# A change to a kernel

A Trainium2 kernel in raw Bass. Each change is traced through the code before it is run; then its result is given, and at the end why.

## The inputs

The reference program's inputs, by name, type and shape:

~~~text
x: float32 [32, 128, 128]
ctx_1024: float32 [32, 77, 128]
mask_BxSxS2_ik0: int32 [32, 128, 77]
mask_1x1xSxS2_ik0: int32 [1, 1, 128, 77]
L0_xattn_Wq: float32 [128, 1024]
L0_xattn_Wk: float32 [128, 1024]
L0_xattn_Wv: float32 [128, 1024]
L0_xattn_Wo: float32 [1024, 128]
L0_ffn_kernel: float32 [128, 128]
L0_ffn_bias: float32 [128]
L0_ffn_a: float32 [128, 16]
L0_ffn_b: float32 [16, 128]
L1_xattn_Wq_w: float32 [128, 128]
L1_xattn_Wq_b: float32 [128]
L1_xattn_Wk_w: float32 [128, 128]
L1_xattn_Wk_b: float32 [128]
L1_xattn_Wv_w: float32 [128, 128]
L1_xattn_Wv_b: float32 [128]
L1_xattn_Wo_w: float32 [128, 128]
L1_xattn_Wo_b: float32 [128]
L1_ffn_w_gate: float32 [512, 128]
L1_ffn_w_up: float32 [512, 128]
L1_ffn_w_down: float32 [128, 512]
~~~

## The kernel

This version passes the check below. Parts that the changes do not touch are left out, as marked.

~~~python
import math
from contextlib import ExitStack
import numpy as np
import concourse.bass as bass
from concourse import mybir
ALU = mybir.AluOpType
ACT = mybir.ActivationFunctionType
F32 = mybir.dt.float32
BF16 = mybir.dt.bfloat16
F32R = mybir.dt.float32r
I32 = mybir.dt.int32
AX = mybir.AxisListType.X
R_ADD = bass.bass_isa.ReduceOp.add
R_MAX = bass.bass_isa.ReduceOp.max
B, S, D, KL = 32, 128, 128, 77
PAIRS = B // 2
# ... lines 17 to 19 left out
FF = 512
# ... lines 21 to 28 left out
def constants():
# ... lines 30 to 48 left out
    rows = np.arange(128)
    blk = (rows[:, None] // DK1 % 8 == np.arange(8)[None, :]).astype(np.float32)
    half = (rows[:, None] // 64 == np.arange(2)[None, :]).astype(np.float32)
    eighth = ((rows[:, None] // RPAD == np.arange(8)[None, :]) & (rows[:, None] % RPAD < KR)).astype(np.float32)
    return {
        "c_rope": rope, "c_id": np.eye(128, dtype=np.float32), "c_idb": bits(np.eye(128)),
        "c_fold0": bits(fold0), "c_fold1": bits(fold1),
        "c_blocks": np.concatenate([blk, half, eighth], 1),
# ... lines 57 to 64 left out
class Steps:
    def __init__(self, engine, sem):
        self.engine, self.sem, self.n, self.base = engine, sem, 0, 0
# ... lines 68 to 70 left out
    def wait(self):
        self.engine.wait_ge(self.sem, self.base + self.n)
# ... lines 73 to 75 left out
    def enter(self, i, first, per):
        self.before, self.per = self.n, per
        self.base, self.n = i * per + (self.before - first * per), 0
    def leave(self, turns):
        assert self.n == self.per, (self.n, self.per)
        self.base, self.n = 0, self.before + self.per * turns
# ... lines 82 to 103 left out
class FfnWeights:
# ... lines 105 to 132 left out
    def turn(self, pe, bank):
        tensor, ident = self.nc.tensor, self.t["ident"]
        pe.wait_ge(self.row_max, 1)
        tensor.transpose(bank[:, 0:D], self.w_max[:].broadcast_to([D, D]), ident[:])
        tensor.transpose(bank[0:16, D:2 * D], self.t["f0"]["lora_a"][:], ident[:]).then_inc(self.turned, 1)
# ... lines 138 to 141 left out
class Layer1Start:
# ... lines 143 to 180 left out
    def rows(self, dve, steps, p):
        dve.wait_ge(self.rstd_ready, p + 1)
        dve.wait_ge(self.turned, p)
        for j in range(2):
            last = self.nc.vector.tensor_scalar(self.xhat[:, j, :], self.t["x"][:, 2 * p + j, :], self.mv[:, j, 0:1],
                                                self.rstd[:, j:j + 1], ALU.subtract, ALU.mult)
            if j == 0:
                steps.did(last)
        last.then_inc(self.xhat_ready, 1)
    def bias(self, pool, p, bias, ready):
        pool.wait_ge(*ready)
        pool.wait_ge(self.xhat_ready, p + 1)
        rows = self.t["x"][:, bass.ds(2 * p, 2), :]
        self.nc.gpsimd.tensor_tensor(rows, rows, bias[:].broadcast_to([S, 2, D]), ALU.add).then_inc(self.bias_added, 1)
class LastFfnFront:
    G = 4
    def __init__(self, nc, ctx, t):
        sb = lambda name, shape, dt: ctx.enter_context(nc.sbuf_tensor("f1_" + name, shape, dt))
        sem = lambda name: ctx.enter_context(nc.semaphore("f1_" + name))
        G, NC = self.G, FF // 128
# ... lines 201 to 206 left out
        self.st6, self.mv = sb("st6", [S, G, 6], F32), sb("mv", [S, G, 2], F32)
        self.var, self.rstd = sb("var", [S, G], F32), sb("rstd", [S, G, 1], F32)
        self.xhat = sb("xhat", [S, G, D], F32)
        self.x_max, self.step, self.x_scale = sb("x_max", [S, G], F32), sb("step", [S, G], F32), sb("x_scale", [S, G, 1], F32)
        self.x_step, self.g_step, self.u_step = (sb(n, [S, B], F32) for n in ("x_step", "g_step", "u_step"))
        self.xt = sb("xt", [S, G, D], F32)
        self.magic_set, self.w_sums, self.w_means, self.means_read, self.w_quant, self.w_turned, self.w_ready = (
            sem(n) for n in ("magic_set", "w_sums", "w_means", "means_read", "w_quant", "w_turned", "w_ready"))
        self.stats_ready, self.rstd_ready, self.scale_ready, self.xt_ready, self.x_turned, self.xqT_ready, self.steps_ready = (
            sem(n) for n in ("stats_ready", "rstd_ready", "scale_ready", "xt_ready", "x_turned", "xqT_ready", "steps_ready"))
# ... lines 217 to 247 left out
    def turn_weight(self, pe, n, bank):
        pe.wait_ge(self.w_quant, n + 1)
        pe.wait_ge(self.w_ready, n)
        for c in range(FF // 128):
            last = self.nc.tensor.transpose(bank[:].bitcast(BF16)[:, 128 * c:128 * c + 128], self.w_q[n][:, c, :],
                                            self.t["identb"][:])
        last.then_inc(self.w_turned, 1)
    def copy_weight(self, act, n, bank):
        act.wait_ge(self.w_turned, n + 1)
        self.nc.scalar.copy(self.wT[n][:], bank[:].bitcast(BF16)[:, 0:FF].rearrange("p (c d) -> p c d", d=128)).then_inc(
            self.w_ready, 1)
    def gather(self, steps, g, some):
        for j in some:
            steps.did(self.nc.vector.bn_stats(self.st6[:, j, :], self.t["x"][:, self.G * g + j, :]))
    def aggregate(self, steps):
        vector = self.nc.vector
        steps.wait()
        steps.did(vector.memset(self.var[:], EPS))
        for j in range(self.G):
            steps.did(vector.bn_aggr(self.mv[:, j, :], self.st6[:, j, :]))
    def variances(self, steps):
        vector = self.nc.vector
        steps.wait()
        vector.tensor_scalar(self.var[:], self.mv[:, :, 1], EPS, None, ALU.add).then_inc(self.stats_ready, 1)
    def inverse_deviation(self, pool, g):
        pool.wait_ge(self.stats_ready, g + 1)
        self.nc.gpsimd.tensor_tensor(self.rstd[:, :, 0], self.var[:], self.t["minus_half"][:, 0:self.G], ALU.pow).then_inc(
# ... lines 275 to 280 stand in the diff
    def row_maxima(self, steps):
        steps.wait()
        steps.did(self.nc.vector.tensor_reduce(self.x_max[:], self.xhat[:], AX, ALU.max, apply_absolute_value=True))
    def row_steps(self, steps, g):
        vector = self.nc.vector
        steps.wait()
        steps.link(vector.tensor_scalar(self.step[:], self.x_max[:], 1e-5, 1.0 / 127.0, ALU.max, ALU.mult))
        vector.reciprocal(self.x_scale[:, :, 0], self.step[:]).then_inc(self.scale_ready, 1)
        steps.did(vector.tensor_copy(self.x_step[:, bass.ds(self.G * g, self.G)], self.step[:]))
    def weighted_steps(self, steps, lo, hi):
        vector, part = self.nc.vector, slice(lo, hi)
        steps.wait()
        vector.tensor_scalar(self.g_step[:, part], self.x_step[:, part], self.w_mean[:, 0:1], None, ALU.mult)
        vector.tensor_scalar(self.u_step[:, part], self.x_step[:, part], self.w_mean[:, 1:2], None,
                             ALU.mult).then_inc(self.steps_ready, 1)
    def round_rows(self, act, g):
        act.wait_ge(self.scale_ready, g + 1)
        for j in range(self.G):
            last = self.nc.scalar.activation(self.xt[:, j, :], self.xhat[:, j, :], ACT.Identity, bias=self.plus_magic[:, 0, :],
                                             scale=self.x_scale[:, j, :])
        last.then_inc(self.xt_ready, 1)
    def rows(self, pe, g, bank):
        pe.wait_ge(self.xt_ready, g + 1)
        for j in range(self.G):
            last = self.nc.tensor.transpose(bank[:, S * j:S * j + S], self.xt[:, j, :], self.t["ident"][:])
        last.then_inc(self.x_turned, 1)
    def rows_in(self, act, g, bank):
        act.wait_ge(self.x_turned, g + 1)
        self.nc.scalar.activation(self.xqT[:, bass.ds(self.G * g, self.G), :], bank[:].rearrange("p (j s) -> p j s", s=S),
                                  ACT.Identity, bias=self.minus_magic[:, 0:1]).then_inc(self.xqT_ready, 1)
def layer0_attention(nc, ctx, t):
# ... lines 312 to 352 left out
    pa, ps, po = bank[0:2], bank[2:5], bank[5:8]
# ... lines 354 to 366 left out
    X_CHUNKS = 8
# ... lines 368 to 384 left out
    def pairs_loop(engine, slot, steps=None, per=0):
        for p in (0, 1):
            slot(2 * p, p, p % 2, 0, True)
            slot(2 * p + 1, p, p % 2, 1, True)
        with engine.Fori(1, PAIRS // 2 - 1) as i:
            if steps:
                steps.enter(i, 1, per)
            for half in range(2):
                p = 2 * i + half
                for j in range(2):
                    slot(4 * i + 2 * half + j, p, half, j, True)
        if steps:
            steps.leave(PAIRS // 2 - 2)
        for p in (PAIRS - 2, PAIRS - 1):
            for j in range(2):
                slot(2 * p + j, p, p % 2, j, p < PAIRS - 1)
    def more_pre(p):
        return not isinstance(p, int) or p + 2 < PAIRS
    def pair(p, n):
        return isinstance(p, int) and p == n
    def last_pair(p):
        return pair(p, PAIRS - 1)
    def a_count(p, task):
        return 6 * p + task[1] + 1 - task[0]
    def x_chunk(i):
        rows = slice(B // X_CHUNKS * i, B // X_CHUNKS * (i + 1))
        return x[:, rows, :], t["x_dram"][rows].rearrange("b s d -> s b d")
    def sync(sp, second):
# ... lines 413 to 425 left out
        def slot(b, p, P, j, more):
            if j == 0 and more:
                load_next(p, P)
        def load_next(p, P):
            if isinstance(p, int) and p + 2 >= PAIRS:
# ... lines 431 to 433 left out
        pairs_loop(sp, slot)
    def gpsimd(pool, second):
        steps = Steps(pool, pool_step)
# ... lines 437 to 466 left out
        def slot(b, p, P, j, more):
            if j == 0:
                if more:
                    for k in range(Q_GROUPS):
                        rope_turn(p + 1, 1 - P, k)
                if more_pre(p):
                    pre(p + 2)
            elif more:
                for k in range(2):
                    rope_keys(p + 1, 1 - P, k)
                if pair(p, PAIRS - 2):
                    t["start"].deviation(pool, 0)
        pairs_loop(pool, slot, steps, 12)
    def vector(dve, second):
        steps = Steps(dve, dve_step)
        def masks(p, P):
            dve.wait_ge(inputs_in[P], 32 * (p // 2) + 32 if isinstance(p, int) else (p - P) * 16 + 32)
# ... lines 484 to 507 left out
        def split_turned(p, P):
            dve.wait_ge(hi_ready, p + 1)
            nc.vector.tensor_tensor(xT_lo[:], pa[0][:, 0:2 * S], xT_hi[:].bitcast(F32), ALU.subtract).then_inc(a_free[0], 1)
            nc.vector.tensor_tensor(ctxT_lo[P][:], ctxT[:], ctxT_hi[P][:].bitcast(F32), ALU.subtract).then_inc(ctx_ready, 1)
        def rope_queries(p, P, k):
# ... lines 513 to 516 left out
            pv = pa[bk][:]
# ... lines 518 to 522 left out
        def rope_keys(p, P, k):
# ... lines 524 to 527 left out
            pv = pa[bk][:, 0:n * KL]
# ... lines 529 to 533 left out
        def rope_last_keys(p, P):
# ... lines 535 to 538 left out
            pv = pa[bk][:, 0:n * KL]
            view = lambda a: a[:, 0:n * KL].rearrange("p (n s) -> p n s", s=KL)
            steps.link(nc.vector.tensor_tensor(view(k_turned[0]), view(pa[bk]),
                                               rope[:, 3:4, 0:KL].broadcast_to([128, n, KL]), ALU.mult))
            steps.did(nc.vector.tensor_tensor(view(pa[bk]), view(pa[bk]),
# ... lines 544 to 548 left out
        def maxima(b, P, j):
            for m in range(3):
# ... lines 551 to 553 left out
                if m < 2:
                    rows = am[P][:, j, first:first + 2 * n - 1:2]
                else:
                    rows = am[P][:, j, first:first + 4].rearrange("p (i e) -> p e i", e=2)
                nc.vector.tensor_reduce(rows, ps[bk][:, 0:n * KL].rearrange("p (h k) -> p h k", k=KL),
# ... lines 559 to 598 left out
        def slot(b, p, P, j, more):
            first = isinstance(b, int) and b == 0
            if j == 0:
                if last_pair(p):
                    t["start"].rows(dve, steps, 0)
                    t["ffn_weights"].quantise(dve, steps, pa[0])
# ... lines 605 to 609 left out
                if last_pair(p):
                    t["ffn_weights"].add_lora(dve, steps, pa[0])
# ... lines 612 to 620 left out
                if more_pre(p):
                    statistics(p + 2)
                    masks(p + 2, P)
            else:
# ... lines 625 to 627 left out
                if more_pre(p):
# ... lines 629 to 637 left out
                if pair(p, PAIRS - 2):
# ... lines 639 to 641 left out
                if pair(p, PAIRS - 2):
                    t["ffn_weights"].row_maxima(dve)
                    t["start"].masks(dve, steps)
                if more_pre(p):
                    split_turned(p + 2, P)
        pairs_loop(dve, slot, steps, 46)
        next(second)
        residual(B - 1)
    def scalar(act, second):
        def transposed(p, P):
            act.wait_ge(a_full[0], a_count(p, TURN) + 1)
            nc.scalar.copy(ctxT[:], pa[0][:, 2 * S:2 * S + 2 * KL])
            nc.scalar.copy(ctxT_hi[P][:], pa[0][:, 2 * S:2 * S + 2 * KL])
            nc.scalar.copy(xT_hi[:], pa[0][:, 0:2 * S]).then_inc(hi_ready, 1)
        def values_in(p, P, v):
            bk = V_TASK[v][0]
            act.wait_ge(a_full[bk], a_count(p, V_TASK[v]) + 1)
            nc.scalar.copy(vs[P][:, v // 2, 8 * (v % 2):8 * (v % 2) + 8, 0:DK0],
                           pa[bk][0:KL, :].rearrange("p (h d) -> p h d", d=DK0)).then_inc(a_free[bk], 1)
# ... lines 661 to 701 left out
        def slot(b, p, P, j, more):
            first = isinstance(b, int) and b == 0
            if j == 0:
                exps(b, (0,))
                if not first:
                    turned_out(b - 1, 0)
                values_in(p, P, 3)
                exps(b, (1, 2, 3))
                if not first:
                    turned_out(b - 1, 1)
                if more:
                    cast_queries(p + 1, 1 - P, 0)
                    values_in(p + 1, 1 - P, 0)
                if last_pair(p):
                    next(second)
                fold_in(b + 1)
                if more:
                    cast_queries(p + 1, 1 - P, 1)
                    cast_queries(p + 1, 1 - P, 2)
            else:
                exps(b, (0, 1))
                turned_out(b - 1, 0)
                turned_out(b - 1, 1)
                exps(b, (2, 3))
                if more:
                    cast_queries(p + 1, 1 - P, 3)
                    for k in range(3):
                        cast_keys(p + 1, 1 - P, k)
                    values_in(p + 1, 1 - P, 1)
                    values_in(p + 1, 1 - P, 2)
                if more_pre(p):
                    transposed(p + 2, P)
                if more:
                    fold_in(b + 1)
                if last_pair(p):
                    next(second)
        pairs_loop(act, slot)
        turned_out(B - 1, 0)
        turned_out(B - 1, 1)
    def tensor(pe, second):
        def transposes(p, P):
            pe.wait_ge(xhat_ready, p + 1)
            pe.wait_ge(a_free[0], a_count(p, TURN))
            for j in range(2):
                nc.tensor.transpose(pa[0][:, j * S:(j + 1) * S], xhat[:, j, :], t["ident"][:])
            for j in range(2):
                last = nc.tensor.transpose(pa[0][:, 2 * S + j * KL:2 * S + (j + 1) * KL], ctx_in[P][:, j, :],
# ... lines 749 to 754 left out
        def project_queries(p, ks):
            for k in ks:
# ... lines 757 to 760 left out
                for i in range(2):
                    cols = slice(256 * k + 128 * i, 256 * k + 128 * i + 128)
                    last = split_product(pa[bk][:, 256 * i:256 * i + 256], wq_hi[:, cols], wq_lo[:, cols], xT_hi[:], xT_lo[:])
                last.then_inc(a_full[bk], 1)
        def project_keys(p, k):
# ... lines 766 to 768 left out
            for i in range(hi - lo):
                last = nc.tensor.matmul(pa[bk][:, 2 * KL * i:2 * KL * i + 2 * KL],
                                        wk[:, 128 * (lo + i):128 * (lo + i) + 128], ctxT[:], start=True, stop=True)
            last.then_inc(a_full[bk], 1)
        def project_values(p, P, v):
# ... lines 774 to 776 left out
            rows, cols = slice(KL * (v // 2), KL * (v // 2) + KL), slice(512 * (v % 2), 512 * (v % 2) + 512)
            split_product(pa[bk][0:KL, :], ctxT_hi[P][:, rows], ctxT_lo[P][:, rows], wv_hi[:, cols],
# ... lines 779 to 802 left out
        def scores(b, P, j, half):
            pair = (2 * half, 2 * half + 1)
            for g in pair:
                pe.wait_ge(s_free[ST_BANK[g]], ST_COUNT[g](b))
            for i in range(4):
                for g in pair:
# ... lines 809 to 812 left out
            for g in pair:
# ... lines 814 to 817 left out
        def values(b, P, j, r):
            for g in PV_GROUPS[r]:
                pe.wait_ge(s_free[ST_BANK[g]], ST_COUNT[g](b) + 1)
            if r == 2 and not (isinstance(b, int) and b == 0):
                pe.wait_ge(out_added, b)
            for i, h in enumerate(PV_HEADS[r]):
                for rows in HALVES:
                    last = nc.tensor.matmul(po[r][rows, VW * i:VW * (i + 1)], probs[:, PROBS_SLOT[h], rows], vs[P][:, j, h, :],
# ... lines 826 to 862 left out
        def slot(b, p, P, j, more):
            first = isinstance(b, int) and b == 0
            if j == 0:
# ... lines 866 to 868 left out
                if last_pair(p):
                    pe.wait_ge(a_free[0], 6 * PAIRS)
                    t["ffn_weights"].turn(pe, pa[0])
# ... lines 872 to 879 left out
                if last_pair(p):
                    t["ffn_weights"].lora(pe, pa[0])
# ... lines 882 to 890 left out
            else:
# ... lines 892 to 914 left out
                if more_pre(p):
# ... lines 916 to 920 left out
        pairs_loop(pe, slot)
        next(second)
        out_projection(B - 1)
    return dict(sync=sync, gpsimd=gpsimd, vector=vector, scalar=scalar, tensor=tensor)
def layer1_attention(nc, ctx, t):
# ... lines 926 to 960 left out
    m_full, fold_ready, maxima_ready, half_done = sem("m_full"), sem("fold_ready"), sem("maxima_ready"), sem("half_done")
    vals_ready = sem("vals_ready")
    keys_ready, cast_done = [sem(f"keys_ready{j}") for j in range(2)], [sem(f"cast_done{j}") for j in range(2)]
    o_full, o_free = [sem(f"o_full{i}") for i in range(2)], [sem(f"o_free{i}") for i in range(2)]
    dve_step, pool_step = sem("dve_step"), sem("pool_step")
    t["second_free"] = o_free
    f_xT_ready, f_product, f_done = (sem(n) for n in ("f_xT_ready", "f_product", "f_done"))
    pa, pm, px, pr, ps, po = bank[0], bank[1], bank[2:4], bank[4], bank[5:7], bank[7]
    first_free, first_added = t["first_free"], t["first_added"]
    SCORES = (ps[0][:], ps[1][:], pr[:, 256:512])
    TURNED, PROJECTED = po[:, 256:256 + S], po[:, 384:384 + D]
    MAXIMA = px[0][:].bitcast(BF16)[0:FOLD, 0:S]
    HALVES = (slice(0, S // 2), slice(S // 2, S))
# ... lines 974 to 993 stand in the diff
        return isinstance(p, int) and p == n
    def spread(engine, P, j):
        engine.tensor_tensor(
            keys[P][:, j, 0:512].rearrange("p (h k) -> p h k", k=KM),
            k1[:, j:j + 1, 0:KM].broadcast_to([D, 8, KM]),
            BLK.rearrange("p (h a) -> p h a", a=1).broadcast_to([D, 8, KM]), ALU.mult)
        return engine.tensor_tensor(
            keys[P][:, j, 512:640].rearrange("p (h k) -> p h k", k=RPAD)[:, :, 0:KR],
# ... lines 1002 to 1014 stand in the diff
        sp.wait_ge(masks_ready, 1)
        load(0, 0)
        load(1, 1)
        pairs_loop(sp, slot)
        yield
    def gpsimd(pool, third):
        steps = Steps(pool, pool_step)
        pool.wait_ge(masks_ready, 1)
        pool.wait_ge(t["first_scores"][0], 4 * (B - 2))
        for i in range(2):
            nc.gpsimd.memset(keys[i][:, :, 512:].rearrange("p j (h k) -> p j h k", k=RPAD)[:, :, :, KR:], 0.0).then_inc(setup, 1)
        nc.gpsimd.memset(ctx8[:], 0.0).then_inc(setup, 1)
        pool.wait_ge(setup, 3)
# ... lines 1028 to 1036 left out
        def out_bias(p):
            pool.wait_ge(setup, 3)
            pool.wait_ge(xhat_ready, p + 1)
            rows = x[:, bass.ds(2 * p, 2), :]
            nc.gpsimd.tensor_tensor(rows, rows, bo[:].broadcast_to([S, 2, D]), ALU.add).then_inc(bias_added, 1)
# ... lines 1042 to 1052 left out
                last = nc.gpsimd.tensor_tensor(
                    vals[P][:, j, 1, :, 0:DK1].rearrange("p (r h) d -> p r h d", r=2),
                    vtmp[:, j, 1, :].rearrange("p (r h d) -> p r h d", r=2, d=DK1),
                    EIGHTH.rearrange("p (a h b) -> p a h b", a=1, b=1).broadcast_to([128, 2, 8, DK1]), ALU.mult)
                last.then_inc(vals_ready, 1)
        def ffn_bias(p):
            start.bias(pool, p, bias0, (setup, 3))
        front.magic(pool)
        ffn_bias(0)
        start.deviation(pool, 1)
        deviation(0)
        out_bias(0)
        ffn_bias(1)
        spread_keys(0, 0)
# ... lines 1067 to 1082 stand in the diff
                out_bias(p + 2)
        pairs_loop(pool, slot, steps, 4)
        yield
    def vector(dve, third):
        steps = Steps(dve, dve_step)
        def statistics(p):
            dve.wait_ge(fold_set, 1)
            dve.wait_ge(f_done, p + 1)
            for j in range(2):
                steps.did(nc.vector.bn_stats(st6[:, j, :], x[:, 2 * p + j, :]))
            steps.wait()
            steps.did(nc.vector.memset(var[:], EPS))
            for j in range(2):
                steps.did(nc.vector.bn_aggr(mv[:, j, :], st6[:, j, :]))
# ... lines 1097 to 1107 left out
        def queries(p, P):
            dve.wait_ge(k_ready, p + 1)
            nc.vector.scalar_tensor_tensor(q1[P][:], pa[:, 0:2 * S].rearrange("p (j s) -> p j s", s=S), bq[:, 0:1],
# ... lines 1111 to 1128 left out
        def ffn_residual(p):
            dve.wait_ge(f_product, p + 1)
            dve.wait_ge(start.bias_added, p + 1)
            rows = x[:, bass.ds(2 * p, 2), :]
            nc.vector.tensor_tensor(rows, pm[:, 0:2 * D].rearrange("p (j d) -> p j d", d=D), rows, ALU.add).then_inc(f_done, 1)
        dve.wait_ge(mask_turned, 1)
        steps.did(nc.vector.tensor_copy(fold[:], pm[:].bitcast(BF16)[0:FOLD, 0:S]))
        steps.did(nc.vector.tensor_copy(kept_all[:], pm[:, 128:128 + 2 * S].rearrange("p (j s) -> p j s", s=S)))
        nc.vector.tensor_tensor(bo[:, 0, :], pm[:, 384:384 + D], bo[:, 0, :], ALU.add).then_inc(fold_set, 1)
        steps.wait()
        yield
        start.statistics(steps, 1)
        ffn_residual(0)
        statistics(0)
        yield
        normalised_rows(0)
        start.rows(dve, steps, 1)
        yield
        ffn_residual(1)
        statistics(1)
        queries(0, 0)
        yield
# ... lines 1151 to 1157 stand in the diff
            if not first:
                normalise(b - 1)
            if j == 0 and more_pre(p):
                start.rows(dve, steps, p + 2)
            if j == 1 and more_pre(p):
                ffn_residual(p + 2)
                statistics(p + 2)
            if turn(P, j, g, 0):
                front.gather(steps, g, (0, 1, 2))
            if turn(P, j, g, 1):
                front.gather(steps, g, (3,))
                front.aggregate(steps)
            if turn(P, j, g, 2):
# ... lines 1171 to 1177 stand in the diff
            if pair(p, 1) and j == 0:
                front.weight_steps(dve, steps, pm)
            if pair(p, PAIRS - 2):
                front.quantise_weight(steps, j)
# ... lines 1182 to 1188 stand in the diff
                front.variances(steps)
            if not first:
                dve.wait_ge(bias_added, p + j)
                residual(b - 1)
            if j == 0 or more:
                maxima(b + 1)
            if j == 0 and more:
                queries(p + 1, 1 - P)
        pairs_loop(dve, slot, steps, 56)
        normalise(B - 1)
        next(third)
        residual(B - 1)
    def scalar(act, third):
        def transposed(p, P):
            act.wait_ge(a_turned, p + 1)
            nc.scalar.copy(xT[:], pa[:, 0:2 * S])
            nc.scalar.copy(ctxT[:], pa[:, 2 * S:2 * S + 2 * KL]).then_inc(turned_in, 1)
# ... lines 1206 to 1210 left out
        def keys_in(p):
            act.wait_ge(qk_full, p + 1)
            act.wait_ge(keys_ready[1], p)
            nc.scalar.activation(k1[:], pa[:, 2 * S:2 * S + 2 * KL].rearrange("p (j k) -> p j k", k=KL), ACT.Identity,
                                 bias=bk[:, 0:1]).then_inc(k_ready, 1)
        def values_in(p):
            act.wait_ge(values_full, p + 1)
            act.wait_ge(vals_ready, 2 * p)
            nc.scalar.copy(vtmp[:].rearrange("p j m d -> p (j m d)"), pa[:]).then_inc(vals_in, 1)
# ... lines 1220 to 1237 left out
        def ffn_turned(p):
            act.wait_ge(start.turned, p + 1)
            act.wait_ge(f_product, p)
            nc.scalar.copy(f_xT[:], pm[:, 0:2 * S].rearrange("p (j s) -> p j s", s=S)).then_inc(f_xT_ready, 1)
        act.wait_ge(setup, 3)
        act.wait_ge(fold_set, 1)
        ffn_turned(0)
        yield
        transposed(0, 0)
        ffn_turned(1)
        keys_in(0)
        repeat_context(0)
        cast_queries(0, 0)
        cast_keys(0, 0, 0)
# ... lines 1252 to 1258 stand in the diff
                transposed(p + 1, 1 - P)
            if j == 1 and more:
                cast_keys(p + 1, 1 - P, 0)
            if not first:
                turned_out(b - 1)
            exps(b)
            if j == 0:
                if more_pre(p):
                    ffn_turned(p + 2)
                if more:
                    keys_in(p + 1)
                    repeat_context(p + 1)
                    cast_queries(p + 1, 1 - P)
# ... lines 1272 to 1281 stand in the diff
                front.copy_weight(act, 1 + j, pa)
        act.wait_ge(front.magic_set, 2)
        pairs_loop(act, slot)
        next(third)
        turned_out(B - 1)
    def tensor(pe, third):
        def transposes(p, P):
            pe.wait_ge(xhat_ready, p + 1)
            pe.wait_ge(inputs_in[P], 16 * (p // 2) + 16 if isinstance(p, int) else (p - P) * 8 + 16)
            pe.wait_ge(vals_in, p)
            for j in range(2):
                nc.tensor.transpose(pa[:, j * S:(j + 1) * S], xhat[:, j, :], t["ident"][:])
            for j in range(2):
                last = nc.tensor.transpose(pa[:, 2 * S + j * KL:2 * S + (j + 1) * KL], ctx_in[P][:, j, :],
                                           t["ident"][0:KL, 0:KL])
            last.then_inc(a_turned, 1)
        def queries_keys(p):
            pe.wait_ge(turned_in, p + 1)
            nc.tensor.matmul(pa[:, 0:2 * S], wq[:], xT[:], start=True, stop=True)
            nc.tensor.matmul(pa[:, 2 * S:2 * S + 2 * KL], wk[:], ctxT[:], start=True, stop=True).then_inc(qk_full, 1)
        def values_rows(p):
            pe.wait_ge(q_ready, p + 1)
            pe.wait_ge(ctx_repeated, p + 1)
            for j in range(2):
                nc.tensor.matmul(pa[:, 2 * j * D:(2 * j + 1) * D], ctx2[:, j, :, :], wv[:], start=True, stop=True)
                last = nc.tensor.matmul(pa[:, (2 * j + 1) * D:(2 * j + 2) * D], ctx8[:, j, :, :], wv[:],
# ... lines 1308 to 1338 left out
        def scores(b, P, j):
            for g in (2, 1, 0):
                pe.wait_ge(s_free[g], b)
            def score(g, i, half, tile, first):
                return nc.tensor.matmul(SCORES[g][:, i * S:(i + 1) * S], keys[P][FEATURES[half], j, 128 * tile:128 * tile + 128],
                                        q1[P][FEATURES[half], j, :], start=first, stop=False, skip_group_check=True)
# ... lines 1345 to 1360 left out
        def values(b, p, P, j):
            pe.wait_ge(vals_ready, 2 * p + 2)
            pe.wait_ge(o_free[1], 2 * b)
            if isinstance(b, int) and b == 0:
                pe.wait_ge(first_added, B)
            N = DK1 + 1
            for tile in range(8):
                if tile % 4 == 0:
                    pe.wait_ge(s_free[tile // 4], b + 1)
                for rows in HALVES:
                    nc.tensor.matmul(po[rows, 2 * N * tile:2 * N * (tile + 1)], probs[:, tile, rows],
# ... lines 1372 to 1374 left out
            for r in range(2):
                for rows in HALVES:
                    last = nc.tensor.matmul(po[rows, 8 * N * r:8 * N * (r + 1)], probs[:, 8 + r, rows],
# ... lines 1378 to 1387 left out
        def ffn_turn(p):
            pe.wait_ge(start.xhat_ready, p + 1)
            pe.wait_ge(f_done, p)
            for j in range(2):
                last = nc.tensor.transpose(pm[:, j * S:(j + 1) * S], start.xhat[:, j, :], t["ident"][:])
            last.then_inc(start.turned, 1)
        def ffn_project(p):
            pe.wait_ge(f_xT_ready, p + 1)
            for j in range(2):
                last = nc.tensor.matmul(pm[:, j * D:(j + 1) * D], f_xT[:, j, :], w0[:], start=True, stop=True)
            last.then_inc(f_product, 1)
        pe.wait_ge(masks_ready, 1)
        pe.wait_ge(first_free[1], 6 * PAIRS)
        nc.tensor.transpose(pm[:].bitcast(BF16)[0:FOLD, 0:S], am[:], t["identb"][:])
        for j in range(2):
            nc.tensor.transpose(pm[:, 128 + j * S:128 + (j + 1) * S], kept_row[:], t["ident"][:])
        nc.tensor.matmul(pm[:, 384:384 + D], bv[:].broadcast_to([D, S]), wo[:], start=True, stop=True).then_inc(mask_turned, 1)
# ... lines 1405 to 1408 left out
        pe.wait_ge(ffn_ready, 1)
        ffn_project(0)
        yield
        pe.wait_ge(first_free[0], 6 * PAIRS)
        transposes(0, 0)
        ffn_turn(1)
        yield
        queries_keys(0)
        ffn_project(1)
        yield
        values_rows(0)
        yield
        pe.wait_ge(setup, 11)
# ... lines 1422 to 1428 stand in the diff
            scores(b, P, j)
            if not first:
                turn_out(b - 1)
            folds(b)
            if j == 0:
                score_maxima(b + 1, p, P, 1, first)
            elif more:
                score_maxima(b + 1, p + 1, 1 - P, 0, False)
            else:
                out_projection(b - 1)
            if pair(p, 1) and j == 0:
                pe.wait_ge(front.means_read, 1)
            if j == 0 and more_pre(p):
                ffn_turn(p + 2)
            if j == 0 and more:
                queries_keys(p + 1)
            if j == 1 and more:
                values_rows(p + 1)
            if pair(p, PAIRS - 2) and j == 1:
                front.turn_weight(pe, 0, pm)
            if pair(p, PAIRS - 1):
                front.turn_weight(pe, 1 + j, pa)
            values(b, p, P, j)
# ... lines 1452 to 1460 stand in the diff
                turn_maxima(b + 1)
        pairs_loop(pe, slot)
        next(third)
        turn_out(B - 1)
        out_projection(B - 1)
    return dict(sync=sync, gpsimd=gpsimd, vector=vector, scalar=scalar, tensor=tensor)
def layer1_ffn(nc, ctx, t):
    sb = lambda name, shape, dt: ctx.enter_context(nc.sbuf_tensor("f1_" + name, shape, dt))
    sem = lambda name: ctx.enter_context(nc.semaphore("f1_" + name))
    x, bank = t["x"], t["bank"]
    G = 4
    TURNS, UNITS = B // G, B // 2
    NC = FF // 128
    front = t["front"]
    wT, g_step, u_step, xqT = front.wT, front.g_step, front.u_step, front.xqT
    down_step, plus_magic, minus_magic = front.down_step, front.plus_magic, front.minus_magic
    LAST = TURNS - 1
# ... lines 1478 to 1488 left out
    pX, pU, pG, pH, pY = bank[0], (bank[1], bank[4]), bank[2:4], bank[5:7], bank[7]
    def sync(sp):
        def store(g):
            sp.wait_ge(y_free, G * g + G)
            sp.dma_start(t["out"][bass.ds(G * g, G)].rearrange("b s d -> s b d"),
                         x[:, bass.ds(G * g, G), :]).then_inc(t["x_out"], 16)
        with sp.Fori(0, TURNS) as g:
# ... lines 1496 to 1498 left out
    def gpsimd(pool):
        front.inverse_deviation(pool, LAST)
        yield
    def vector(dve):
        steps = Steps(dve, dve_step)
# ... lines 1504 to 1517 left out
            nc.vector.reciprocal(h_scale[h][:], h_step[:]).then_inc(hid_scaled, 1)
        def residual(u):
            h = u % 2
            dve.wait_ge(y_full, 2 * u + 2)
            for e in range(2):
                nc.vector.scalar_tensor_tensor(x[:, 2 * u + e, :], pY[:, D * e:D * e + D], d_step[h][:, e:e + 1],
                                               x[:, 2 * u + e, :], ALU.mult, ALU.add).then_inc(y_free, 1)
        dve.wait_ge(front.steps_ready, 1)
        for e in range(2):
            hidden(0, e)
        yield
        for u in range(UNITS):
            hidden_steps(u)
# ... lines 1531 to 1536 stand in the diff
                hidden(u + 1, 0)
            if u == 0:
                front.aggregate(steps)
            if u + 1 < UNITS:
# ... lines 1541 to 1554 stand in the diff
            for e in range(2):
                if u > 0:
                    act.wait_ge(h_free, 2 * (u - 1) + e + 1)
                act.wait_ge(gate_full, 2 * u + e + 1)
                nc.scalar.activation(silu[:, e, :], pG[e][:], ACT.Silu,
                                     scale=g_step[:, 2 * u + e:2 * u + e + 1]).then_inc(silu_ready, 1)
        def round_hidden(u):
            h = u % 2
            act.wait_ge(hid_scaled, u + 1)
            for e in range(2):
                nc.scalar.activation(ht[:, e, :], hid[h][:, e, :], ACT.Identity, bias=plus_magic[:, 0, :],
                                     scale=h_scale[h][:, e:e + 1]).then_inc(ht_ready, 1)
        def hidden_in(u):
            for e in range(2):
                act.wait_ge(h_turned, 2 * u + e + 1)
                nc.scalar.activation(hqT[:, e], pH[e][:].rearrange("p (c s) -> p c s", s=S), ACT.Identity,
                                     bias=minus_magic[:, 0:1]).then_inc(hqT_ready, 1)
        act.wait_ge(front.steps_ready, 1)
# ... lines 1573 to 1595 stand in the diff
                             start=True, stop=True).then_inc(gate_full, 1)
            nc.tensor.matmul(pU[e][:], xqT[:, 2 * u + e, :], wT[1][:].rearrange("p c d -> p (c d)"),
                             start=True, stop=True).then_inc(up_full, 1)
        def turn_hidden(u):
            for e in range(2):
                pe.wait_ge(ht_ready, 2 * u + e + 1)
                if u > 0:
                    pe.wait_ge(hqT_ready, 2 * (u - 1) + e + 1)
                for c in range(NC):
                    last = nc.tensor.transpose(pH[e][:, S * c:S * c + S], ht[:, e, S * c:S * c + S], t["ident"][:])
                last.then_inc(h_turned, 1)
        def down(u):
            for e in range(2):
                pe.wait_ge(hqT_ready, 2 * u + e + 1)
                if u == 0:
                    pe.wait_ge(t["second_free"][1], 2 * B)
                elif e == 0:
                    pe.wait_ge(y_free, 2 * u)
                for c in range(NC):
                    last = nc.tensor.matmul(pY[:, D * e:D * e + D], hqT[:, e, c, :],
                                            wT[2][:, c, :], start=c == 0, stop=c == NC - 1)
                last.then_inc(y_full, 1)
        for e in range(2):
            gate_up(0, e)
        yield
        for u in range(UNITS):
            if u + 1 < UNITS:
                gate_up(u + 1, 0)
            if u > 0:
# ... lines 1625 to 1632 stand in the diff
def build(nc, t):
    with ExitStack() as top:
        sb = lambda name, shape, dt: top.enter_context(nc.sbuf_tensor(name, shape, dt))
        t["x"] = sb("x_all", [S, B, D], F32)
        t["ident"] = sb("ident", [128, 128], F32)
        t["identb"] = sb("identb", [128, 128], BF16)
        t["minus_half"] = sb("minus_half", [S, 4], F32)
        single = [top.enter_context(nc.psum_tensor(f"bank{i}", [128, 512], F32)) for i in range(5)]
        t["bank56"] = top.enter_context(nc.psum_tensor("bank56", [128, 1024], F32))
        single.append(top.enter_context(nc.psum_tensor("bank7", [128, 512], F32)))
        t["bank"] = [*single[0:5], t["bank56"][:, 0:512], t["bank56"][:, 512:1024], single[5]]
        t["ids_in"] = top.enter_context(nc.semaphore("ids_in"))
        t["x_out"] = top.enter_context(nc.semaphore("x_out"))
        later_weights(nc, top, t)
# ... lines 1647 to 1650 left out
        def program(engine, name):
            last = third[name](engine)
            after = second[name](engine, last)
            first[name](engine, after)
# ... lines 1655 to 1681 left out
def kernel(**inputs):
# ... lines 1683 to 1692 left out
    t["out"] = nc.dram_tensor("out", (B, S, D), F32, kind="ExternalOutput").ap()
    build(nc, t)
    return run_bass_kernel_spmd(nc, [arrays], core_ids=[0]).results[0]["out"]
~~~

## The check

Each version is built for the chip and then run in the instruction-level simulator with its race detector on. The run must end, and the outputs must be finite and agree with the reference within bounds. A version can fail by a data race, a semaphore race, a deadlock, NaN or inf, wrong values, a read of memory that it has not written, or a refusal by the build. The simulator fills memory that was never written with NaN and refuses most reads of bytes that still belong to an earlier tile. The race detector takes semaphore waits and drains, with what follows from them, as order. Queue order serves between TensorE's matmuls and transposes, except in the row-tile case below; on another engine it does not order a compute instruction's write after an earlier compute instruction's read, whatever the distance. It also counts as data races, when nothing orders them, two engines on one PSUM bank and 32-partition quadrant, reads included; two matmuls from different row tiles of one tiling mode into one bank and quadrant; and two Pool instructions in which different Q7 cores both read or both write the same 16 partitions, the cores being counted from each operand's start partition. A wait on an engine's compute instruction covers its earlier compute instructions. Most reads of SBUF or PSUM bytes last written under another tensor's name are refused, padding included.

## Change 1, to the kernel above

~~~diff
--- before.py
+++ after.py
@@ -275,6 +275,8 @@
             self.rstd_ready, 1)
     def normalised_rows(self, dve, steps, g):
         dve.wait_ge(self.rstd_ready, g + 1)
+        if not isinstance(g, int) or g > 0:
+            dve.wait_ge(self.xt_ready, g)
         for j in range(self.G):
             steps.did(self.nc.vector.tensor_scalar(self.xhat[:, j, :], self.t["x"][:, self.G * g + j, :], self.mv[:, j, 0:1],
                                                    self.rstd[:, j, :], ALU.subtract, ALU.mult))
@@ -974,20 +976,20 @@
     BLK, HALF, EIGHTH = (blocks[:, 0:8], blocks[:, 8:10], blocks[:, 10:18])
     FEATURES = (slice(0, D // 2), slice(D // 2, D))
     def pairs_loop(engine, slot, steps=None, per=0):
-        for p in (0, 1):
-            for j in range(2):
-                slot(2 * p + j, p, p % 2, j, True, None)
-        with engine.Fori(1, PAIRS // 2 - 1) as i:
+        for p in range(4):
+            for j in range(2):
+                slot(2 * p + j, p, p % 2, j, True, p // 2 - 1, p // 2 - 2)
+        with engine.Fori(2, PAIRS // 2 - 1) as i:
             if steps:
-                steps.enter(i, 1, per)
+                steps.enter(i, 2, per)
             for half in range(2):
                 for j in range(2):
-                    slot(4 * i + 2 * half + j, 2 * i + half, half, j, True, i - 1)
+                    slot(4 * i + 2 * half + j, 2 * i + half, half, j, True, i - 1, i - 2)
         if steps:
-            steps.leave(PAIRS // 2 - 2)
+            steps.leave(PAIRS // 2 - 3)
         for p in (PAIRS - 2, PAIRS - 1):
             for j in range(2):
-                slot(2 * p + j, p, p % 2, j, p < PAIRS - 1, PAIRS // 2 - 2)
+                slot(2 * p + j, p, p % 2, j, p < PAIRS - 1, p // 2 - 1, p // 2 - 2)
     def more_pre(p):
         return not (isinstance(p, int) and p + 2 >= PAIRS)
     def pair(p, n):
@@ -1002,13 +1004,13 @@
             k1[:, j:j + 1, KM:KL].broadcast_to([D, 8, KR]),
             BLK.rearrange("p (h a) -> p h a", a=1).broadcast_to([D, 8, KR]), ALU.mult)
     def turn(P, j, g, at):
-        return g is not None and 2 * P + j == at
+        return 2 * P + j == at and not (isinstance(g, int) and g < 0)
     front = t["front"]
     front.xqT = t["spent"]["qb"][:].rearrange("p (b s) -> p b s", s=S)
     def sync(sp, third):
         def load(p, P):
             sp.dma_start(ctx_in[P][:], t["ctx"][bass.ds(2 * p, 2)].rearrange("b k d -> k b d")).then_inc(inputs_in[P], 16)
-        def slot(b, p, P, j, more, g):
+        def slot(b, p, P, j, more, g, prev):
             if j == 0 and more and not (isinstance(p, int) and p + 2 >= PAIRS):
                 sp.wait_ge(turned_in, p + 1)
                 load(p + 2, P)
@@ -1067,16 +1069,17 @@
         deviation(1)
         spread_values(0, 0)
         out_bias(1)
-        def slot(b, p, P, j, more, g):
+        def slot(b, p, P, j, more, g, prev):
             if j == 0 and more_pre(p):
                 start.deviation(pool, p + 2)
+            if turn(P, j, g, 2):
+                front.inverse_deviation(pool, g)
+            if j == 0 and more_pre(p):
                 ffn_bias(p + 2)
             if j == 0 and more:
                 spread_keys(p + 1, 1 - P)
             if j == 1 and more_pre(p):
                 deviation(p + 2)
-            if turn(P, j, g, 1):
-                front.inverse_deviation(pool, g)
             if j == 1 and more:
                 spread_values(p + 1, 1 - P)
             if j == 1 and more_pre(p):
@@ -1151,7 +1154,7 @@
         maxima(0)
         yield
         normalised_rows(1)
-        def slot(b, p, P, j, more, g):
+        def slot(b, p, P, j, more, g, prev):
             first = isinstance(b, int) and b == 0
             if j == 0 and more_pre(p):
                 start.statistics(steps, p + 2)
@@ -1171,7 +1174,8 @@
                 front.normalised_rows(dve, steps, g)
             if turn(P, j, g, 3):
                 front.row_maxima(steps)
-                front.row_steps(steps, g)
+            if turn(P, j, prev, 0):
+                front.row_steps(steps, prev)
             if pair(p, 0):
                 for n in (0, 1) if j == 0 else (2,):
                     front.weight_sum(dve, steps, n)
@@ -1182,7 +1186,7 @@
             if pair(p, PAIRS - 1) and j == 0:
                 front.quantise_weight(steps, 2)
             if pair(p, PAIRS - 1) and j == 1:
-                front.weighted_steps(steps, 0, B - front.G)
+                front.weighted_steps(steps, 0, B - 2 * front.G)
             if j == 1 and more_pre(p):
                 normalised_rows(p + 2)
             if turn(P, j, g, 1):
@@ -1252,7 +1256,7 @@
         yield
         values_in(0)
         cast_keys(0, 0, 1)
-        def slot(b, p, P, j, more, g):
+        def slot(b, p, P, j, more, g, prev):
             first = isinstance(b, int) and b == 0
             fold_in(b)
             if j == 0 and more:
@@ -1272,10 +1276,10 @@
             elif more:
                 values_in(p + 1)
                 cast_keys(p + 1, 1 - P, 1)
-            if turn(P, j, g, 3):
-                front.round_rows(act, g)
-            if turn(P, j, g, 3):
-                front.rows_in(act, g, pm)
+            if turn(P, j, prev, 1):
+                front.round_rows(act, prev)
+            if turn(P, j, prev, 1):
+                front.rows_in(act, prev, pm)
             if pair(p, PAIRS - 2) and j == 1:
                 front.copy_weight(act, 0, pm)
             if pair(p, PAIRS - 1):
@@ -1422,7 +1426,7 @@
         score_maxima(0, 0, 0, 0, True)
         yield
         turn_maxima(0)
-        def slot(b, p, P, j, more, g):
+        def slot(b, p, P, j, more, g, prev):
             first = isinstance(b, int) and b == 0
             if j == 0 and more:
                 transposes(p + 1, 1 - P)
@@ -1452,9 +1456,9 @@
             if pair(p, 0) and j == 1:
                 pe.wait_ge(f_done, 3)
                 front.turn_sums(pe, pm)
-            if turn(P, j, g, 3):
+            if turn(P, j, prev, 1):
                 pe.wait_ge(f_done, p + 3 if more_pre(p) else PAIRS)
-                front.rows(pe, g, pm)
+                front.rows(pe, prev, pm)
             if j == 0 and more_pre(p):
                 ffn_project(p + 2)
             if j == 0 or more:
@@ -1531,6 +1535,7 @@
             if u > 0:
                 residual(u - 1)
             if u == 0:
+                front.row_steps(steps, LAST - 1)
                 dve.wait_ge(t["second_free"][1], 2 * B)
                 front.gather(steps, LAST, range(G))
             if u + 1 < UNITS:
@@ -1541,14 +1546,14 @@
                 hidden(u + 1, 1)
             if u == 0:
                 front.variances(steps)
-            if u == 1:
+            if u == 2:
                 front.normalised_rows(dve, steps, LAST)
-            if u == 2:
+            if u == 3:
                 front.row_maxima(steps)
-            if u == 3:
+            if u == 4:
                 front.row_steps(steps, LAST)
-            if u == 4:
-                front.weighted_steps(steps, B - G, B)
+            if u == 5:
+                front.weighted_steps(steps, B - 2 * G, B)
         residual(UNITS - 1)
     def scalar(act):
         def gate(u):
@@ -1573,23 +1578,23 @@
         gate(0)
         yield
         for u in range(UNITS):
-            if u + 1 == UNITS - 2:
+            if u + 1 == UNITS - 4:
                 act.wait_ge(front.steps_ready, 2)
             if u + 1 < UNITS:
                 gate(u + 1)
             round_hidden(u)
-            if u == 5:
-                front.round_rows(act, LAST)
-            if u == 6:
-                front.rows_in(act, LAST, pX)
+            if u in (1, 5):
+                front.round_rows(act, LAST - 1 + u // 5)
+            if u in (2, 6):
+                front.rows_in(act, LAST - 1 + u // 6, pX)
             hidden_in(u)
     def tensor(pe):
         def gate_up(u, e):
             if u == 0:
-                pe.wait_ge(front.xqT_ready, LAST)
+                pe.wait_ge(front.xqT_ready, LAST - 1)
                 pe.wait_ge(front.w_ready, 3)
-            elif u == UNITS - 2:
-                pe.wait_ge(front.xqT_ready, LAST + 1)
+            elif u >= UNITS - 4:
+                pe.wait_ge(front.xqT_ready, u // 2 + 1)
             if u > 0:
                 pe.wait_ge(h_free, 2 * (u - 1) + e + 1)
             nc.tensor.matmul(pG[e][:], xqT[:, 2 * u + e, :], wT[0][:].rearrange("p c d -> p (c d)"),
@@ -1625,8 +1630,8 @@
                 down(u - 1)
             if u + 1 < UNITS:
                 gate_up(u + 1, 1)
-            if u == 6:
-                front.rows(pe, LAST, pX)
+            if u in (2, 6):
+                front.rows(pe, LAST - 1 + u // 6, pX)
             turn_hidden(u)
         down(UNITS - 1)
     return dict(sync=sync, gpsimd=gpsimd, vector=vector, scalar=scalar, tensor=tensor)
~~~

### Trace

1. The hunks, in order.
 - `normalised_rows`: adds a DVE wait on `xt_ready >= g` for g > 0.
 - `pairs_loop`: pairs 0..3 become static, the Fori starts at 2, and slots gain `prev`.
 - `turn`: tests for g < 0 in place of None.
 - Sync: `slot` signature only.
 - Pool: `inverse_deviation` moves from turn 1 to turn 2.
 - DVE: `row_steps` moves from turn 3 of g to turn 0 for `prev`; `weighted_steps` now covers columns 0..B-2G.
 - ACT: `round_rows` and `rows_in` (bank `pm`) move from turn 3 to turn 1 for `prev`.
 - PE: `rows` (bank `pm`) moves likewise.
 - FFN: group LAST-1 finishes there, with new unit numbers and `xqT_ready` thresholds; `pX` is used at u = 2 and u = 6.

2. Loop arithmetic. PAIRS = 16. Static p = 0,1 give g = -1, prev = -2, and p = 2,3 give g = 0, prev = -1. Fori i = 2..6 gives g = 1..5 and prev = 0..4. The tail p = 14,15 gives g = 6, prev = 5. `steps.enter(i, 2, per)` starts its base at the count before the loop, and `leave(5)` matches five trips. Each trip still holds one gather, aggregate, normalise, maximum and `row_steps`, so 56 is kept. Groups 0..6 are gathered, and 0..5 are stepped in attention.

3. Are `xhat` and `x_scale` overwritten too early? At i = 3, `normalised_rows(2)` in turn 2 waits for `xt_ready >= 2`. `last.then_inc(self.xt_ready, 1)` supplies the second count from `round_rows(1)` in turn 1 of the same trip. The wait covers ACT's reads of both buffers. `round_rows(1)` itself waited for `scale_ready >= 2`, which follows DVE's `row_maxima(1)` through `steps.wait()`. `row_steps(2)` comes after that wait, so its write of `x_scale` is ordered too. `x_max` is written in turn 3, after the previous `row_steps` in turn 0.

4. Does moving `inverse_deviation` make a cycle? In turn 2 Pool runs `start.deviation(p + 2)`, then waits for `stats_ready >= g + 1`, which DVE posted in turn 1. DVE's front normalisation waits for `rstd_ready`. Pool's `ffn_bias`, which needs DVE's `start.xhat_ready`, comes after, so no printed edge points back. `var` is rewritten only after DVE has waited for `rstd_ready`, which covers Pool's read.

5. PE, ACT and DVE on `pm` in a middle trip, i = 3, p = 6, j = 1. `pe.wait_ge(f_done, p + 3 ...)` asks for 9, and `ffn_residual(8)` posts the ninth in DVE's same slot, reading `pm` before it. `rows(1)` then writes all 512 fp32 columns, and `rows_in` waits for `x_turned >= 2`. The next PE writer is `ffn_turn(9)`, in the next j = 0 slot after `folds`. The wait inside `folds` is left out; no fault is built on it.

6. The last trip changes the neighbours. At p = 14, j = 1, `turn(P, j, prev, 1)` is true with prev = 5. So is `if pair(p, PAIRS - 2) and j == 1:`. Both now use `pm` in one slot.
 PE's printed order is `front.turn_weight(pe, 0, pm)`, then `values(b, p, P, j)`, then `front.rows(pe, prev, pm)`.
 ACT's printed order is `front.round_rows(act, prev)`, `front.rows_in(act, prev, pm)`, then `front.copy_weight(act, 0, pm)`.

7. Can PE overwrite the turned weight before ACT copies it? `turn_weight` writes 512 bf16 columns, the first 1024 bytes of the bank, and raises `w_turned` to 1. `rows` then waits for `xt_ready >= 6` and `f_done >= 16`; neither comes from the copy. It writes 512 fp32 columns, 2048 bytes, over the weight. ACT cannot reach `copy_weight` sooner: on its in-order queue `rows_in` stands ahead and waits for `x_turned >= 6`, which only that `rows` posts. So the overwrite precedes the copy on every schedule. Before the change, `rows` ran in turn 3, at p = 13 and p = 15, away from this slot.

8. Is it reported as a race or a hang instead? The two PE writers are transposes on one queue; the Trainium skill page on PSUM says matmul writes land in issue order. The `rows_in` and `copy_weight` reads both follow `x_turned`. The next printed use of bank 1, `pU[0]` in the FFN, waits for `w_ready >= 3`. Every wait is met: `scale_ready` 6 comes from DVE at p = 14, j = 0, and `w_quant` 1 from the quantisation in that same slot. The detector has nothing to flag, and nothing stalls.

9. What does the copy then read? `xt` is `xhat * x_scale + plus_magic`, and `rows_in` subtracts the magic only as it leaves PSUM, so `pm` holds magic plus an integer in fp32. The constant itself is left out. For rounding signed values to integers its usual form is 1.5·2^23, bits 0x4B400000. An integer -1 then gives 0x4B3FFFFF and -127 gives 0x4B3FFF81. Read as bf16, the low halves 0xFFFF down to 0xFF81 have all exponent bits set and a nonzero mantissa, so they are NaN. The copied first 256 fp32 columns hold two whole turned rows of normalised data, about half of it negative. `wT[0]` therefore receives NaNs, and `gate_up` multiplies every `xqT` by it. With some other constant the result would be large finite nonsense.

10. Remaining FFN places. `gate_up(0)` needs `xqT_ready >= 6`, given by groups 0..5; u = 12,13 need 7 and u = 14,15 need 8. `u // 6` maps 2 to group 6 and 6 to group 7, and for rounding `u // 5` maps 1 and 5 likewise. `weighted_steps` covers columns 0..23, then 24..31 at u = 5, before gate 12 waits for `steps_ready >= 2`. `normalised_rows(7)` at u = 2 waits for `xt_ready >= 7`, supplied by ACT at u = 1. `pX` is bank 0, whose weight copies precede `w_ready` 3. These indices agree.

11. Weighing. The overwrite of weight 0 in `pm` at p = 14, j = 1 is certain and fully ordered, so neither a race nor a hang should come first. The bytes copied as bf16 are halves of magic-biased fp32 words, whose low halves are NaN for negative integers. The forecast is NaN in the gate path, with finite wrong values as the alternative if the hidden constant differs.

Verdict before the run: it produces NaN or inf (chance of passing: 4 in 100).

### Result

The version produced NaN or inf.

~~~text
NonfiniteError: bank1 has 16221 nan elements, 24.75128173828125%
~~~

## Trying a fix

Steps 7 and 9 found it. `bank1` is `pm`; 16221 of 65536, just under a quarter, fits `copy_weight` reading its 512 bf16 columns on 128 partitions. The repair tried here puts that read before `rows(5)`; moving ACT's copy up makes `xt_ready >= 6` cover it.

~~~diff
--- before.py
+++ after.py
@@ -1277,10 +1277,10 @@
                 values_in(p + 1)
                 cast_keys(p + 1, 1 - P, 1)
+            if pair(p, PAIRS - 2) and j == 1:
+                front.copy_weight(act, 0, pm)
             if turn(P, j, prev, 1):
                 front.round_rows(act, prev)
             if turn(P, j, prev, 1):
                 front.rows_in(act, prev, pm)
-            if pair(p, PAIRS - 2) and j == 1:
-                front.copy_weight(act, 0, pm)
             if pair(p, PAIRS - 1):
                 front.copy_weight(act, 1 + j, pa)
~~~

ACT now copies weight 0 before `round_rows(5)` posts the sixth `xt_ready`, so PE's `rows(5)` cannot overwrite it. The copy needs only `turn_weight`, which PE issues before `rows` and which waits for `w_quant` from DVE at j = 0, so no cycle appears. That wait also covers `ffn_residual(15)`. No count changes, and `w_ready >= 3` still follows `rows_in(5)`. The remaining risk is a fault in the FFN schedule that the NaN hid. Chance of passing: 91 in 100.

The patched version passed the check.

The run confirms that reading weight 0 before `round_rows(5)` cures the fault; the patched version was not run on a chip. No wait is added, and `xt_ready` 6 now covers the copy too. Every hunk of the change stays. What is given up: in the slot p = 14, j = 1 the rounding can no longer start before PE has turned the weight. The check named no second fault. That `quantise_weight(steps, 0)` posts `w_quant` 1 stands in left-out lines. No run tested the other hunks alone.

## Why change 1 failed

Bytes of a bank that are still needed must be read before the next write over them, so when one queue writes two results to the same bytes and another queue reads both, the reads must alternate with the writes in the same order. Here PE writes the weight first, while ACT's queue put the weight's read last, behind a read that needs the second write. The change made them neighbours by moving `rows` to turn 1 for `prev`. By the in-order PSUM writes and the FIFO ACT queue of the Trainium skill's PSUM page, a chip would copy the same wrong bytes (not run).

The trace in hindsight. The forecast was right. Steps 6 and 7 decided it. Step 11 places the NaN wrongly: "NaN in the gate path". The message names bank1, while `pG` is `bank[2:4]`; `pU[0]` is bank 1 but multiplies `wT[1]`, so the NaN is likely met at the copy's own read of `pm`. Step 9 rested on the left-out magic constant; the share of NaN fits its guess without printing the constant. Step 5 left the wait in `folds` open; the patched version passed with it unchanged.

To carry over. When a software-pipelining change moves a user of a shared PSUM bank to another slot, list every other user of the same bytes that it now passes or meets, in the loop and in the peeled first and last trips, and compare the order of the writes with the order of the reads.
